# A change to a kernel

A Trainium2 kernel in Tile. Each change is traced through the code before it is run; then its result is given, and at the end why.

## The inputs

From the reference program:

~~~python
kernel_name = 'mk_perceiver_d1_seqx_r2_420c5b'
~~~

The reference program's inputs, by name, type and shape:

~~~text
x: float32 [8, 64, 512]
ctx_1024: float32 [8, 1601, 512]
L0_xattn_Wq: float32 [512, 512]
L0_xattn_Wk: float32 [512, 512]
L0_xattn_Wv: float32 [512, 512]
L0_xattn_gru_wih: float32 [1536, 512]
L0_xattn_gru_whh: float32 [1536, 512]
L0_xattn_gru_bih: float32 [1536]
L0_xattn_gru_bhh: float32 [1536]
L0_xattn_slot_norm_w: float32 [512]
L0_xattn_input_norm_w: float32 [512]
L0_attn_Wqkv: float32 [1536, 512]
L0_attn_bqkv: float32 [1536]
L0_attn_Wo: float32 [512, 512]
L0_attn_bo: float32 [512]
L0_ffn_router_w: float32 [512, 8]
L0_ffn_router_b: float32 [8]
L0_ffn_routed_w1: float32 [8, 512, 256]
L0_ffn_routed_w3: float32 [8, 512, 256]
L0_ffn_routed_w2: float32 [8, 256, 512]
L0_ffn_shared_w1: float32 [2, 512, 256]
L0_ffn_shared_w3: float32 [2, 512, 256]
L0_ffn_shared_w2: float32 [2, 256, 512]
~~~

## The kernel

This version passes the check below.

~~~python
from contextlib import ExitStack
import concourse.bass as bass
import concourse.tile as tile
from concourse import mybir
from concourse.bass import ts
from concourse.masks import make_identity
from concourse._compat import with_exitstack
F32 = mybir.dt.float32
I32 = mybir.dt.int32
AF = mybir.ActivationFunctionType
ALU = mybir.AluOpType
AX = mybir.AxisListType
P = 128
D = 512
DC = D // P
B, S = 8, 64
NPAIR = B * S // P
M = 1601
MT = 12
TAIL = M - MT * P
NMT = MT + 1
ITERS = 3
HEADS, HD = 16, 32
E, E_SH, HF = 8, 2, 256
TOP = 2
DX = D + 2
NB_MOST = 12
NB = (TOP * B * S + E * (P - 1)) // P
RSQRT_SEED = 0x5F3759DF
GROUPS = ((0, 384), (384, 768), (768, 1152), (1152, M))
GW = max(hi - lo for lo, hi in GROUPS)
@with_exitstack
def perceiver_kernel(
    ctx: ExitStack,
    tc: tile.TileContext,
    x, ctxp, wq, wk, wv, wihT, whhT, bih, bhh, snw, inw,
    wqkvT, bqkv, woT, bo,
    rw, rb, w1, w3, w2, sw1, sw3, sw2,
    out,
):
    nc = tc.nc
    const = ctx.enter_context(tc.tile_pool(name="const", bufs=1))
    big = ctx.enter_context(tc.tile_pool(name="big", bufs=1))
    small = ctx.enter_context(tc.tile_pool(name="small", bufs=3))
    ps = ctx.enter_context(tc.tile_pool(name="ps", bufs=4, space=bass.MemoryType.PSUM))
    dram = ctx.enter_context(
        tc.tile_pool(name="dram", bufs=1, space=bass.MemoryType.DRAM)
    )
    phase = ctx.enter_context(ExitStack())
    def phase_pool(name):
        phase.close()
        return phase.enter_context(tc.tile_pool(name=name, bufs=1, reuse_waits="tile"))
    SLOTS = {"w": (7, NPAIR * DX), "nat": (5, 4 * D), "ctxT": (5, 4 * D)}
    def chunk(name, tag="w"):
        bufs, width = SLOTS[tag]
        return big.tile([P, width], F32, tag=tag, name=name, bufs=bufs)
    def chunk3(name, tag="w", a=DC):
        return chunk(name, tag)[:, :2048].rearrange("p (a f) -> p a f", a=a)
    def bank(name, tag="ring"):
        return ps.tile([P, 512], F32, tag=tag, name=name)
    copies = [0]
    def evacuate(dst, src):
        copies[0] += 1
        if copies[0] % 2:
            nc.vector.tensor_copy(dst, src)
        else:
            nc.scalar.copy(dst, src)
    def rsqrt(dst, v, n, name):
        nc.vector.tensor_scalar(
            dst.bitcast(I32), v.bitcast(I32), 1, None, ALU.logical_shift_right
        )
        nc.vector.tensor_scalar(
            dst.bitcast(I32), dst.bitcast(I32), -1.0, float(RSQRT_SEED), ALU.mult, ALU.add
        )
        t = small.tile([P, 2 * NMT], F32, tag="newton", name=f"newton_{name}")[:, :n]
        for _ in range(3):
            nc.vector.tensor_mul(t, dst, dst)
            nc.vector.scalar_tensor_tensor(t, t, -0.5, v, ALU.mult, ALU.mult)
            nc.vector.scalar_tensor_tensor(dst, t, 1.5, dst, ALU.add, ALU.mult)
    ident = const.tile([P, P], F32, name="ident")
    make_identity(nc, ident)
    def transpose4(src, name, rows=P, tag="ring"):
        pt = bank(f"tr_{name}", tag).rearrange("p (c m) -> p c m", c=DC)
        for c in range(DC):
            nc.tensor.transpose(pt[:, c, :rows], src[:rows, ts(c, P)], ident[:rows, :rows])
        return pt[:, :, :rows]
    xall = const.tile([P, NPAIR, D], F32, name="xall")
    def queue(dst, src):
        return tc.keep_in_program_order(nc.sync.dma_start(dst, src))
    def load_w(src, j, name, eng=None, dst=None):
        t = chunk3(name) if dst is None else dst
        issue = eng if eng is queue else eng.dma_start
        issue(t, src[:, ts(j, 512)].rearrange("(c p) f -> p c f", p=P))
        return t
    wq_s, wk_s = chunk3("wq", "nat"), chunk3("wk", "nat")
    for c in range(DC):
        nc.scalar.dma_start(wq_s[:, c, :], wq[ts(c, P), :])
        queue(wk_s[:, c, :], wk[ts(c, P), :])
    snw_s = const.tile([P, DC], F32, name="snw_s")
    inw_s = const.tile([P, DC], F32, name="inw_s")
    with nc.allow_non_contiguous_dma(reason="two short vectors onto partitions"):
        nc.gpsimd.dma_start(snw_s, snw.rearrange("(c p) -> p c", p=P))
        nc.gpsimd.dma_start(inw_s, inw.rearrange("(c p) -> p c", p=P))
    queue(xall, x.rearrange("(t p) d -> p t d", p=P))
    qscale = const.tile([P, DC], F32, name="qscale")
    nc.vector.tensor_scalar_mul(qscale, inw_s, float(D) ** -0.5)
    rw_s = const.tile([P, DC, E], F32, name="rw_s")
    nc.gpsimd.dma_start(rw_s, rw.rearrange("(c p) e -> p c e", p=P))
    wih_s = [chunk3("wih_0"), chunk3("wih_1")]
    wvv = load_w(wv, 0, "wv", queue)
    load_w(wihT, 0, "wih_0", queue, wih_s[0])
    rb_b = const.tile([P, E], F32, name="rb_b")
    nc.gpsimd.dma_start(rb_b, rb.partition_broadcast(P))
    ones = const.tile([P, 1], F32, name="ones")
    nc.gpsimd.memset(ones, 1.0)
    def matmul4(dst, lhsT, rhs, start=True, stop=True):
        for c in range(DC):
            nc.tensor.matmul(
                dst, lhsT=lhsT(c), rhs=rhs(c),
                start=start and c == 0, stop=stop and c == DC - 1,
            )
    pw = [bank(f"pwqk_{dc}") for dc in range(DC)]
    for c in range(DC):
        for dc in range(DC):
            nc.tensor.matmul(
                pw[dc], lhsT=wq_s[:, c, ts(dc, P)], rhs=wk_s[:, c, :],
                start=c == 0, stop=c == DC - 1,
            )
    def layernorm(src, name, n=1):
        mv = small.tile([P, NPAIR, 2], F32, tag="mv", name=f"mv_{name}")
        for i in range(n):
            st = small.tile([P, 6], F32, tag="bnst", name=f"bnst_{name}_{i}")
            nc.vector.bn_stats(st, src[:, i, :])
            nc.vector.bn_aggr(mv[:, i, :], st)
        v = small.tile([P, NPAIR], F32, tag="lnv", name=f"lnv_{name}")[:, :n]
        r = small.tile([P, NPAIR], F32, tag="lnr", name=f"lnr_{name}")[:, :n]
        nc.vector.tensor_scalar_add(v, mv[:, :n, 1], 1e-5)
        rsqrt(r, v, n, f"ln_{name}")
        return mv, r
    def normalised(dst, src, mv, r, i):
        nc.vector.tensor_scalar(
            dst, src, mv[:, i, 0:1], r[:, i : i + 1], ALU.subtract, ALU.mult
        )
    mv0, r0 = layernorm(xall, "in", NPAIR)
    kept = [
        [
            dram.tile([P, DC * (hi - lo)], F32, name=f"kept_{b}_{g}")
            for g, (lo, hi) in enumerate(GROUPS)
        ]
        for b in range(B)
    ]
    rms_of, inv_of = {}, {}
    lead = [(t, it) for t in (0, 2) for it in range(ITERS)]
    trail = [(t, it) for t in (1, 3) for it in range(ITERS)]
    stages = [("X", lead[0]), ("Y", lead[0])]
    for n in range(len(trail)):
        both = trail[n : n + 1] + lead[n + 1 : n + 2]
        stages += [("X", u) for u in both] + [("Y", u) for u in both]
    tiles = {}
    held = {"nat": 0, "tail": 0, "ctxT": 0}
    plan = {"nat": [], "tail": [], "ctxT": []}
    BUFS = {"nat": SLOTS["nat"][0], "tail": 2, "ctxT": SLOTS["ctxT"][0]}
    for pos, (half, (t, it)) in enumerate(stages):
        if half == "Y" or it == 0:
            for k in range(3):
                for j in range(2):
                    plan["nat"].append((pos, ("row", half, t, it, j, k)))
            for j in range(2):
                plan["tail"].append((pos, ("row", half, t, it, j, 3)))
        if half == "X":
            for g in range(len(GROUPS)):
                for j in range(2):
                    plan["ctxT"].append((pos, ("col" if it else "made", half, t, it, j, g)))
    def load(key):
        kind, half, t, it, j, k = key
        b, name = 2 * t + j, f"{2 * t + j}_{k}_{half}{it}"
        if kind == "col":
            lo, hi = GROUPS[k]
            ct = chunk(f"pT_{name}", "ctxT")[:, : DC * (hi - lo)]
            queue(ct, kept[b][k])
            tiles[key] = ct.rearrange("p (c m) -> p c m", c=DC)
        elif k < 3:
            c = chunk(f"pn_{name}", "nat").rearrange("p (a f) -> p a f", a=4)
            src = ctxp[b, : MT * P, :].rearrange("(p i) d -> p i d", i=MT)
            queue(c, src[:, 4 * k : 4 * k + 4, :])
            tiles[key] = c
        else:
            tl = big.tile([P, D], F32, tag="tail", name=f"tail_{name}", bufs=BUFS["tail"])
            queue(tl[:TAIL], ctxp[b, MT * P :, :])
            tiles[key] = tl
    def pump():
        while True:
            ready = [
                (q[0][0], tag) for tag, q in plan.items()
                if q and q[0][1][0] != "made" and held[tag] < BUFS[tag]
            ]
            if not ready:
                return
            tag = min(ready)[1]
            held[tag] += 1
            load(plan[tag].pop(0)[1])
    def done(tag, n=1):
        held[tag] -= n
        pump()
    def row_tile(half, t, it, j, i):
        c = tiles[("row", half, t, it, j, i // 4)]
        return c[:, i % 4, :] if i < MT else c[:TAIL]
    def row_used(i):
        if i % 4 == 3:
            done("nat")
        elif i == MT:
            done("tail")
    def prepare(t):
        ss = small.tile([P, NMT, 2], F32, tag="pss", name=f"pss_{t}", bufs=4)
        nc.gpsimd.memset(ss, 0.0)
        for g, (lo, hi) in enumerate(GROUPS):
            for j in range(2):
                b = 2 * t + j
                key = plan["ctxT"].pop(0)[1]
                assert key == ("made", "X", t, 0, j, g)
                held["ctxT"] += 1
                ct = chunk(f"pT_{b}_{g}_a", "ctxT")[:, : DC * (hi - lo)]
                c3 = ct.rearrange("p (c m) -> p c m", c=DC)
                for i in range(lo // P, (hi + P - 1) // P):
                    src = row_tile("X", t, 0, j, i)
                    k = src.shape[0]
                    junk = work.tile([P, D], F32, tag="junk", name=f"junk_{b}_{i}")
                    nc.scalar.activation(
                        junk[:k], src, AF.Square, accum_out=ss[:k, i, j : j + 1]
                    )
                    evacuate(
                        c3[:, :, i * P - lo : i * P - lo + k],
                        transpose4(src, f"p_{b}_{i}", k, "gate"),
                    )
                    row_used(i)
                nc.gpsimd.dma_start(kept[b][g], ct)
                tiles[key] = c3
            yield g
        v = small.tile([P, NMT, 2], F32, tag="pv", name=f"pv_{t}", bufs=2)
        nc.vector.tensor_scalar(v, ss, 1.0 / D, 1e-6, ALU.mult, ALU.add)
        ri = const.tile([P, NMT, 2], F32, name=f"inv_{t}")
        flat = "p i j -> p (i j)"
        rsqrt(ri.rearrange(flat), v.rearrange(flat), 2 * NMT, f"p_{t}")
        rms = const.tile([P, NMT, 2], F32, name=f"rms_{t}")
        nc.vector.tensor_mul(rms, v, ri)
        inv_of[t], rms_of[t] = ri, rms
    bq_t = const.tile([P, 3 * HEADS], F32, name="bq_t")
    b_i = const.tile([P, 3 * D], F32, name="b_i")
    b_hn = const.tile([P, D], F32, name="b_hn")
    nc.gpsimd.dma_start(b_i, bih.partition_broadcast(P))
    nc.gpsimd.dma_start(b_hn, bhh[2 * D :].partition_broadcast(P))
    work = phase_pool("slot_work")
    held["nat"] = 2
    pump()
    load_w(wihT, 1, "wih_1", queue, wih_s[1])
    wih_2 = []
    for c, tag in enumerate(("r", "z", "sT", "quT")):
        w = work.tile([P, D], F32, tag=tag, name=f"wih_2_{c}", bufs=1 if c < 2 else 2)
        queue(w, wihT[ts(c, P), 2 * D :])
        wih_2.append(w)
    wqk = chunk3("wqk")
    for dc in range(DC):
        if dc % 2:
            nc.vector.tensor_scalar_mul(wqk[:, dc, :], pw[dc], snw_s[:, dc : dc + 1])
        else:
            nc.scalar.mul(wqk[:, dc, :], pw[dc], snw_s[:, dc : dc + 1])
    b_h = work.tile([P, NMT * P], F32, tag="wide", name="b_h", bufs=3)[:, : 2 * D]
    nc.gpsimd.dma_start(b_h, bhh[: 2 * D].partition_broadcast(P))
    nc.vector.tensor_add(b_i[:, : 2 * D], b_i[:, : 2 * D], b_h)
    slots_of, sT_of = {}, {}
    def attend(t, it, first=lambda g: None):
        n = f"{t}_{it}"
        slots = slots_of[t]
        sT = work.tile([P, DC, P], F32, tag="sT", name=f"sT_{n}", bufs=2)
        nc.vector.tensor_copy(sT, transpose4(slots, f"s_{n}"))
        sT_of[t] = sT
        ss = small.tile([P, 1], F32, tag="sss", name=f"sss_{n}")
        junk = work.tile([P, D], F32, tag="junk", name=f"junk_{n}")
        nc.scalar.activation(junk, slots, AF.Square, accum_out=ss)
        nc.vector.tensor_scalar(ss, ss, 1.0 / D, 1e-6, ALU.mult, ALU.add)
        ri = small.tile([P, 1], F32, tag="sri", name=f"sri_{n}")
        pq = bank(f"pq_{n}")
        matmul4(pq, lambda c: sT[:, c, :], lambda c: wqk[:, c, :])
        q = work.tile([P, D], F32, tag="nat", name=f"q_{n}", bufs=2)
        nc.scalar.copy(q, pq)
        rsqrt(ri, ss, 1, f"s_{n}")
        qT = work.tile([P, DC, P], F32, tag="quT", name=f"qT_{n}", bufs=2)
        nc.vector.tensor_mul(
            qT, transpose4(q, f"q_{n}"), qscale.unsqueeze(2).to_broadcast([P, DC, P])
        )
        raw = work.tile([P, NMT * P], F32, tag="wide", name=f"raw_{n}", bufs=3)
        for g, (lo, hi) in enumerate(GROUPS):
            first(g)
            sc = bank(f"sc_{n}_{g}")[:, : hi - lo]
            cols = [tiles[("col" if it else "made", "X", t, it, j, g)] for j in range(2)]
            for c in range(DC):
                for j in range(2):
                    nc.tensor.matmul(
                        sc[j * S : (j + 1) * S, :],
                        lhsT=qT[:, c, ts(j, S)], rhs=cols[j][:, c, :],
                        start=c == 0, stop=c == DC - 1,
                    )
            done("ctxT", 2)
            nc.scalar.mul(raw[:, lo:hi], sc, ri)
        e = work.tile([P, NMT * P], F32, tag="wide", name=f"e_{n}", bufs=3)
        mx = small.tile([P, 2 * NMT], F32, tag="mx", name=f"mx_{n}")
        sm = small.tile([P, 2 * NMT], F32, tag="sm", name=f"sm_{n}")
        inv = inv_of[t].rearrange("p i j -> p (i j)")
        rms = rms_of[t].rearrange("p i j -> p (i j)")
        part = work.tile([P, P], F32, tag="part", name=f"part_{n}", bufs=2)
        for lo in range(0, NMT, 4):
            hi = min(lo + 4, NMT)
            k = P if lo < MT else TAIL
            pt = bank(f"tr_e_{n}_{lo}")[:k, : (hi - lo) * P]
            for i in range(lo, hi):
                nc.tensor.transpose(pt[:, ts(i - lo, P)], raw[:, i * P : i * P + k], ident)
            r, w = slice(2 * lo, 2 * hi), 2 * (hi - lo)
            def rows3(v):
                return v.rearrange("p (r k) -> p r k", k=S)
            def wide(v):
                return v[:k, r].unsqueeze(2).to_broadcast([k, w, S])
            ee = rows3(e[:k, lo * P : hi * P])
            mxr, smr = mx[:k, r], sm[:k, r]
            nc.vector.reduce_max(mxr, rows3(pt), axis=AX.X)
            nc.vector.tensor_sub(ee, rows3(pt), wide(mx))
            nc.vector.tensor_mul(ee, ee, wide(inv))
            nc.scalar.activation(ee, ee, AF.Exp)
            nc.vector.reduce_sum(smr, ee, axis=AX.X)
            nc.vector.reciprocal(smr, smr)
            nc.vector.tensor_mul(smr, smr, inv[:k, r])
            nc.vector.tensor_mul(ee, ee, wide(sm))
            prod = raw[:k, lo * P : hi * P]
            nc.gpsimd.tensor_mul(rows3(prod), ee, wide(rms))
            if hi - lo > 1:
                nc.gpsimd.tensor_add(prod[:, : 2 * P], prod[:, : 2 * P], prod[:, 2 * P :])
                one = part if lo == 0 else prod[:, :P]
                nc.gpsimd.tensor_add(one, prod[:, :P], prod[:, P : 2 * P])
            if lo:
                nc.gpsimd.tensor_add(part[:k], part[:k], prod[:, :P])
        return e.rearrange("p (i k) -> p i k", k=P), part
    def recur(t, it):
        n = f"{t}_{it}"
        banks = [bank(f"{g}_{n}", "gate") for g in ("pr", "pz", "phn", "pxn")]
        for j, pg in enumerate(banks[:3]):
            matmul4(
                pg, lambda c: sT_of[t][:, c, :], lambda c: whh_s[j][:, c, :], stop=j == 2
            )
        return banks
    def update(t, it, att, banks=None):
        n = f"{t}_{it}"
        e, part = att
        slots = slots_of[t]
        H = D // 2
        pu, rs = bank(f"pu_{n}"), bank(f"rs_{n}")
        for i in range(NMT):
            k = P if i < MT else TAIL
            for j in range(2):
                nc.tensor.matmul(
                    pu[j * S : (j + 1) * S, :],
                    lhsT=e[:k, i, ts(j, S)], rhs=row_tile("Y", t, it, j, i),
                    start=i == 0, stop=i == MT,
                )
                row_used(i)
        tc.keep_in_program_order(
            nc.tensor.matmul(rs[:, :1], lhsT=part, rhs=ones, start=True, stop=True)
        )
        pr, pz, phn, pxn = banks or recur(t, it)
        cs = small.tile([P, 1], F32, tag="cs", name=f"cs_{n}")
        nc.vector.tensor_scalar_add(cs, rs[:, :1], 1e-6)
        nc.vector.reciprocal(cs, cs)
        upd = work.tile([P, D], F32, tag="nat", name=f"upd_{n}", bufs=2)
        nc.vector.tensor_scalar_mul(upd[:, :H], pu[:, :H], cs)
        nc.scalar.mul(upd[:, H:], pu[:, H:], cs)
        uT = work.tile([P, DC, P], F32, tag="quT", name=f"uT_{n}", bufs=2)
        nc.vector.tensor_copy(uT, transpose4(upd, f"u_{n}"))
        for j, pg in enumerate((pr, pz, pxn)):
            matmul4(
                pg, lambda c: uT[:, c, :], lambda c: wvi[j][:, c, :], start=j == 2
            )
        r = work.tile([P, D], F32, tag="r", name=f"r_{n}")
        z = work.tile([P, D], F32, tag="z", name=f"z_{n}")
        new = work.tile([P, D], F32, tag="slots", name=f"slots_{t}_{it + 1}", bufs=4)
        nc.vector.tensor_add(new, phn, b_hn)
        nc.vector.tensor_add(r, pr, b_i[:, :D])
        nc.scalar.activation(r, r, AF.Tanh, scale=0.5)
        nc.vector.tensor_add(z, pz, b_i[:, D : 2 * D])
        nc.scalar.activation(z, z, AF.Tanh, scale=0.5)
        nc.vector.scalar_tensor_tensor(new, r, 1.0, new, ALU.add, ALU.mult)
        nc.vector.scalar_tensor_tensor(r, new, 0.5, pxn, ALU.mult, ALU.add)
        nc.vector.tensor_add(r, r, b_i[:, 2 * D :])
        nc.scalar.activation(r, r, AF.Tanh)
        nc.vector.tensor_sub(new, slots, r)
        nc.vector.scalar_tensor_tensor(new, z, 1.0, new, ALU.add, ALU.mult)
        nc.vector.scalar_tensor_tensor(new, new, 0.5, r, ALU.mult, ALU.add)
        slots_of[t] = new
        if it == ITERS - 1:
            add = nc.vector if (t, it) == trail[-1] else nc.gpsimd
            add.tensor_add(xall[:, t, :], xall[:, t, :], new)
    wvi = [chunk3(f"wvi_{j}") for j in range(3)]
    whh_s = []
    def fold_values(j):
        for dc in range(DC):
            pw = bank(f"pwvi_{j}_{dc}")
            matmul4(
                pw, lambda c: wvv[:, c, ts(dc, P)],
                lambda c: wih_s[j][:, c, :] if j < 2 else wih_2[c],
            )
            nc.scalar.mul(wvi[j][:, dc, :], pw, inw_s[:, dc : dc + 1])
    def start_group(g):
        if g % 2:
            return
        for n in (g, g + 1):
            next(columns)
            if g == 0:
                fold_values(n)
        if g == 0:
            whh_s.extend(load_w(whhT, j, f"whh_{j}", queue) for j in range(2))
        if g:
            for _ in columns:
                pass
    att = {}
    for pos, (half, (t, it)) in enumerate(stages[:-1]):
        if pos == 1:
            fold_values(2)
            whh_s.append(load_w(whhT, 2, "whh_2", queue))
        if half == "Y":
            update(t, it, att.pop(t))
            continue
        if it == 0:
            slots_of[t] = work.tile([P, D], F32, tag="slots", name=f"slots_{t}_0", bufs=4)
            normalised(slots_of[t], xall[:, t, :], mv0, r0, t)
            columns = prepare(t)
            if pos == 0:
                done("nat", 2)
                att[t] = attend(t, it, start_group)
                continue
            for _ in columns:
                pass
        att[t] = attend(t, it)
    NI = 8
    A = 4
    scale = float(HD) ** -0.5
    bq_n = work.tile([P, DX], F32, tag="junk", name="bq_n")[: 3 * HEADS, :P]
    bq_n = bq_n.rearrange("n (q c) -> n q c", q=4)
    for q in range(4):
        queue(bq_n[:, q, :], bqkv.rearrange("(n c) -> n c", c=HD))
    wqkv_s = [
        load_w(wqkvT, j, f"wqkv_{j}", queue, chunk3(f"wqkv_{j}", "ctxT")) for j in range(3)
    ]
    wo_s = load_w(woT, 0, "wo", queue, chunk3("wo", "ctxT"))
    pb = bank("tr_bq")
    nc.tensor.transpose(
        pb[:, : 3 * HEADS], bq_n.rearrange("n q c -> n (q c)"), ident[: 3 * HEADS, : 3 * HEADS]
    )
    nc.vector.tensor_copy(bq_t, pb[:, : 3 * HEADS])
    heads_of, vn_of, psc_of, po_of = {}, {}, {}, {}
    def attn_qkv(t, mv, r, i, tag):
        hx = work.tile([P, D], F32, tag="nat", name=f"ha_{t}", bufs=2)
        normalised(hx, xall[:, t, :], mv, r, i)
        hT = work.tile([P, DC, P], F32, tag="quT", name=f"haT_{t}", bufs=2)
        nc.scalar.copy(hT, transpose4(hx, f"ha_{t}"))
        heads = chunk(f"heads_{t}", tag)
        tr = []
        for j in range(3):
            pp = bank(f"pqkv_{t}_{j}")
            matmul4(pp, lambda c: hT[:, c, :], lambda c: wqkv_s[j][:, c, :])
            blk = work.tile([P, D], F32, tag="slots", name=f"qkvT_{t}_{j}", bufs=4)
            nc.vector.transpose(blk, pp)
            re = heads[:, ts(j, D)].rearrange("p (i g a) -> p i g a", i=NI, a=A)
            bias = bq_t[:, ts(j, HEADS)].unsqueeze(2).unsqueeze(3)
            nc.gpsimd.tensor_add(
                re.rearrange("p i g a -> p g i a"),
                blk.rearrange("p (g i a) -> p g i a", g=HEADS, a=A),
                bias.to_broadcast([P, HEADS, NI, A]),
            )
            tr.append(re.rearrange("p i g a -> p i (g a)"))
        pv = bank(f"pv_{t}").rearrange("p (i c) -> p i c", i=4)
        for ip in range(4):
            nc.tensor.transpose(
                pv[:, ip, :], tr[2][:, 2 * ip : 2 * ip + 2, :].rearrange("p i s -> p (i s)"),
                ident,
            )
        if t % 2 == 0:
            wide = work.tile([P, NMT * P], F32, tag="wide", name=f"vn_{t}", bufs=3)
            vn_of[t], vn_of[t + 1] = (
                wide[:, ts(h, D)].rearrange("p (i c) -> p i c", i=4) for h in range(2)
            )
        nc.scalar.copy(vn_of[t], pv)
        heads_of[t] = tr
    def attn_scores(tp):
        psc = [
            bank(f"psc_{tp}_{q}", "gate").rearrange("p (i t) -> p i t", t=64) for q in range(4)
        ]
        for h in range(2):
            qT, kT, _ = heads_of[2 * tp + h]
            for i in range(NI):
                for q in range(4):
                    r = slice(q * 32, (q + 1) * 32)
                    nc.tensor.matmul(
                        psc[q][h * 64 : h * 64 + 64, i, :],
                        lhsT=qT[r, i, :], rhs=kT[r, i, :], start=True, stop=True,
                    )
        psc_of[tp] = psc
    def attn_softmax(tp):
        psc = psc_of[tp]
        po = po_of[tp] = [
            bank(f"po_{tp}_{par}").rearrange("p (h s) -> p h s", h=2) for par in range(2)
        ]
        for q in range(4):
            mx = small.tile([P, NI], F32, tag="amx", name=f"amx_{tp}_{q}", bufs=2)
            nc.vector.reduce_max(mx, psc[q], axis=AX.X)
            e = work.tile([P, NI, 64], F32, tag="sT", name=f"ae_{tp}_{q}", bufs=2)
            nc.vector.tensor_sub(e, psc[q], mx.unsqueeze(2).to_broadcast([P, NI, 64]))
            nc.scalar.activation(e, e, AF.Exp, scale=scale)
            sm = small.tile([P, NI], F32, tag="asm", name=f"asm_{tp}_{q}", bufs=2)
            nc.vector.reduce_sum(sm, e, axis=AX.X)
            nc.vector.reciprocal(sm, sm)
            nc.vector.tensor_mul(e, e, sm.unsqueeze(2).to_broadcast([P, NI, 64]))
            pt = bank(f"pat_{tp}_{q}").rearrange("p (i s) -> p i s", i=4)
            for ip in range(4):
                nc.tensor.transpose(
                    pt[:, ip, :],
                    e[:, 2 * ip : 2 * ip + 2, :].rearrange("p i s -> p (i s)"),
                    ident,
                )
            eT = work.tile([P, 4, P], F32, tag="nat", name=f"aeT_{tp}_{q}", bufs=2)
            nc.scalar.copy(eT, pt)
            for ip in range(4):
                for h in range(2):
                    for par in range(2):
                        r = slice(par * 64, par * 64 + 64)
                        nc.tensor.matmul(
                            po[par][q * 32 : q * 32 + 32, h, ts(ip, 64)],
                            lhsT=vn_of[2 * tp + h][r, ip, ts(q, 32)],
                            rhs=eT[r, ip, ts(h, 64)],
                            start=True, stop=True,
                        )
    def attn_out(tp):
        po = po_of[tp]
        for h in range(2):
            t = 2 * tp + h
            oT = work.tile([P, HEADS, 4, 2, A], F32, tag="slots", name=f"oT_{t}", bufs=4)
            for par in range(2):
                copy = (nc.vector.tensor_copy, nc.scalar.copy)[par]
                copy(
                    oT[:, :, :, par, :].rearrange("p g i a -> p i g a"),
                    po[par][:, h, :].rearrange("p (i g a) -> p i g a", i=4, a=A),
                )
            on = work.tile([P, D], F32, tag="nat", name=f"on_{t}", bufs=2)
            nc.vector.transpose(on, oT.rearrange("p g i r a -> p (g i r a)"))
            onT = work.tile([P, DC, P], F32, tag="quT", name=f"onT_{t}", bufs=2)
            nc.scalar.copy(onT, transpose4(on, f"on_{t}"))
            pp = bank(f"pwo_{t}")
            matmul4(pp, lambda c: onT[:, c, :], lambda c: wo_s[:, c, :])
            nc.vector.tensor_add(xall[:, t, :], pp, xall[:, t, :])
    NT = NPAIR * P
    HC = HF // P
    lg = const.tile([P, NPAIR, E], F32, name="lg")
    def load_expert(n, tags, wa, wb, wc, behind=lambda inst: inst):
        up = chunk3(f"up_{n}", tags[0])
        behind(queue(up[:, :, :HF], wa.rearrange("(c p) f -> p c f", p=P)))
        queue(up[:, :, HF:], wb.rearrange("(c p) f -> p c f", p=P))
        dn = chunk(f"dn_{n}", tags[1])[:, : HC * D].rearrange("p (c f) -> p c f", c=HC)
        queue(dn, wc.rearrange("(c p) f -> p c f", p=P))
        return up, dn
    def ffn_norm(tp):
        mv, r = layernorm(xall[:, 2 * tp : 2 * tp + 2, :], f"ffn_{tp}", 2)
        for h in range(2):
            t = 2 * tp + h
            normalised(rows_h[:, t, :D], xall[:, t, :], mv, r, h)
            nc.scalar.copy(hT[:, :, ts(t, P)], transpose4(rows_h[:, t, :D], f"hf_{t}"))
            nc.gpsimd.tensor_copy(rows_of[1][:, t, :D], rows_h[:, t, :D])
        for h in range(2):
            t = 2 * tp + h
            pl = bank(f"pl_{t}")
            matmul4(pl[:, :E], lambda c: hT[:, c, ts(t, P)], lambda c: rw_s[:, c, :])
            nc.vector.tensor_add(lg[:, t, :], pl[:, :E], rb_b)
    def gated(dst, th, pa, pb):
        nc.scalar.activation(th, pa, AF.Tanh, scale=0.5)
        nc.vector.scalar_tensor_tensor(th, th, 1.0, pa, ALU.add, ALU.mult)
        nc.vector.scalar_tensor_tensor(dst, th, 0.5, pb, ALU.mult, ALU.mult)
    def shared_up(e, tp, tags):
        up = shared[e][0]
        n = f"s{e}_{tp}"
        cols = ts(tp, 2 * P)
        g = chunk(f"g_{n}", tags[1])[:, :D] if tags[1] in SLOTS else work.tile(
            [P, D], F32, tag=tags[1], name=f"g_{n}", bufs=3
        )
        g = g.rearrange("p (c m) -> p c m", c=HC)
        for hc in range(HC):
            pab = bank(f"pab_{n}_{hc}")
            pa, pb = pab[:, : 2 * P], pab[:, 2 * P :]
            matmul4(pa, lambda c: up[:, c, ts(hc, P)], lambda c: hT[:, c, cols])
            matmul4(pb, lambda c: up[:, c, ts(HC + hc, P)], lambda c: hT[:, c, cols])
            th = work.tile([P, D], F32, tag=tags[0], name=f"th_{n}_{hc}")[:, : 2 * P]
            gated(g[:, hc, :], th, pa, pb)
        return g
    def shared_down(e, tp, g, at=lambda add: add()):
        dn = shared[e][1]
        for h in range(2):
            t = 2 * tp + h
            py = bank(f"py_s{e}_{tp}_{h}")
            for hc in range(HC):
                nc.tensor.matmul(
                    py, lhsT=g[:, hc, ts(h, P)], rhs=dn[:, hc, :],
                    start=hc == 0, stop=hc == HC - 1,
                )
            at(lambda t=t, py=py: tc.keep_in_program_order(
                nc.vector.tensor_add(xall[:, t, :], py, xall[:, t, :])
            ))
    mv, r = layernorm(xall[:, :2, :], "att_01", 2)
    attn_qkv(0, mv, r, 0, "w")
    attn_qkv(1, mv, r, 1, "ctxT")
    update(*trail[-1], att.pop(trail[-1][0]))
    attn_scores(0)
    mv, r = layernorm(xall[:, 2:3, :], "att_2")
    attn_qkv(2, mv, r, 0, "nat")
    bo_b = big.tile([P, D], F32, tag="tail", name="bo_b", bufs=BUFS["tail"])
    queue(bo_b, bo.partition_broadcast(P))
    for t in range(3):
        nc.gpsimd.tensor_add(xall[:, t, :], xall[:, t, :], bo_b)
    xbuf = dram.tile([NB * P, DX], F32, name="xbuf")
    back = dram.tile([TOP * NPAIR * P, D], F32, name="back")
    zeros = work.tile([P, DX], F32, tag="junk", name="zeros")
    nc.gpsimd.memset(zeros, 0.0)
    nc.gpsimd.memset(zeros[:, D : D + 1].bitcast(I32), TOP * NPAIR * P)
    tc.keep_in_program_order(nc.gpsimd.dma_start(
        xbuf.rearrange("(b p) d -> p b d", p=P),
        zeros.unsqueeze(1).to_broadcast([P, NB, DX]),
    ))
    hT = chunk3("hT")
    rows_of = []
    for i in range(TOP):
        rows = chunk(f"rows_{i}")[:, : NPAIR * DX].rearrange("p (t d) -> p t d", d=DX)
        nc.gpsimd.iota(
            rows[:, :, D].bitcast(I32), pattern=[[P, NPAIR]], base=i * NPAIR * P,
            channel_multiplier=1,
        )
        rows_of.append(rows)
    rows_h = rows_of[0]
    shared = [
        load_expert(f"s{e}", ("w", "nat"), sw1[e], sw3[e], sw2[e]) for e in range(E_SH)
    ]
    room = big.tile([P, D], F32, tag="tail", name="room", bufs=BUFS["tail"])
    taken = [0]
    def part_of(*shape):
        n = shape[0] * shape[-1] if len(shape) > 1 else shape[0]
        lo = taken[0]
        taken[0] += n
        v = room[:, lo : lo + n]
        return v.rearrange("p (t e) -> p t e", e=shape[-1]) if len(shape) > 1 else v
    before, every, numbers = part_of(P), part_of(P), part_of(NB)
    rank, base = part_of(NPAIR, E), part_of(NPAIR, E)
    sums = [part_of(E + E) for _ in range(4)]
    nc.gpsimd.memset(room, 0.0)
    nc.gpsimd.memset(before, 1.0)
    nc.gpsimd.affine_select(
        out=before, in_=before, compare_op=ALU.is_ge, fill=0.0, base=-1,
        pattern=[[1, P]], channel_multiplier=-1,
    )
    nc.gpsimd.memset(every, 1.0)
    for n in range(NB):
        nc.gpsimd.memset(numbers[:, n : n + 1], float(n))
    for e in range(E):
        nc.gpsimd.memset(rank[:, :, e : e + 1], float(E - e))
    attn_softmax(0)
    mv, r = layernorm(xall[:, 3:4, :], "att_3")
    attn_qkv(3, mv, r, 0, "nat")
    nc.gpsimd.tensor_add(xall[:, 3, :], xall[:, 3, :], bo_b)
    attn_scores(1)
    attn_out(0)
    attn_softmax(1)
    ffn_norm(0)
    attn_out(1)
    g_00 = shared_up(0, 0, ("z", "nat"))
    ffn_norm(1)
    work = phase_pool("ffn_work")
    def const_tile(shape, name, dtype=F32):
        return work.tile(shape, dtype, tag=name, name=name)
    def e_tile(name):
        return const_tile([P, NPAIR, E], name)
    def row(name, dtype=F32):
        return const_tile([P, NPAIR], name, dtype)
    def wide(v):
        return v.unsqueeze(2).to_broadcast([P, NPAIR, E])
    hot, top = [], []
    left = lg
    for i in range(TOP):
        m = row(f"top{i}")
        nc.vector.reduce_max(m, left, axis=AX.X)
        o = e_tile(f"hot{i}")
        nc.vector.tensor_tensor(o, left, wide(m), ALU.is_equal)
        nc.vector.tensor_mul(o, o, rank)
        first = row(f"first{i}")
        nc.vector.reduce_max(first, o, axis=AX.X)
        nc.vector.tensor_tensor(o, o, wide(first), ALU.is_equal)
        hot.append(o)
        top.append(m)
        if i == 0:
            left = e_tile("left")
            nc.vector.scalar_tensor_tensor(left, o, -3.0e38, lg, ALU.mult, ALU.add)
    picked = e_tile("picked")
    nc.vector.tensor_add(picked, hot[0], hot[1])
    sums_00 = []
    shared_down(0, 0, g_00, sums_00.append)
    pc = bank("counts")
    flat = "p t e -> p (t e)"
    nc.tensor.matmul(
        pc[:, : NPAIR * E], lhsT=before, rhs=picked.rearrange(flat), start=True, stop=True
    )
    nc.tensor.matmul(
        pc[:, NPAIR * E : 2 * NPAIR * E], lhsT=every, rhs=picked.rearrange(flat),
        start=True, stop=True,
    )
    tot = e_tile("tot")
    nc.vector.tensor_copy(tot.rearrange(flat), pc[:, NPAIR * E : 2 * NPAIR * E])
    for t in range(1, NPAIR):
        nc.vector.tensor_add(base[:, t, :], base[:, t - 1, :], tot[:, t - 1, :])
    count = const_tile([P, E], "count")
    nc.vector.tensor_add(count, base[:, NPAIR - 1, :], tot[:, NPAIR - 1, :])
    blocks = sums[0][:, E:]
    nc.vector.tensor_scalar(blocks, count, 0.0, None, ALU.is_gt)
    for n in range(1, NT // P):
        nc.vector.scalar_tensor_tensor(
            blocks, count, float(n * P), blocks, ALU.is_gt, ALU.add
        )
    for i, shift in enumerate((1, 2, 4)):
        nc.vector.tensor_add(
            sums[i + 1][:, E:], sums[i][:, E:], sums[i][:, E - shift : 2 * E - shift]
        )
    end, begin = sums[3][:, E:], sums[3][:, E - 1 : 2 * E - 1]
    owner = const_tile([P, NB, E], "owner")
    nc.vector.tensor_tensor(
        owner, end.unsqueeze(1).to_broadcast([P, NB, E]),
        numbers.unsqueeze(2).to_broadcast([P, NB, E]), ALU.is_le,
    )
    own = const_tile([P, NB], "own")
    nc.vector.reduce_sum(own, owner, axis=AX.X)
    nc.vector.tensor_scalar(own, own, float(E - 1), None, ALU.min)
    own_i = const_tile([P, NB], "own_i", I32)
    nc.vector.tensor_copy(own_i, own)
    used = const_tile([P, 1], "used", I32)
    nc.vector.tensor_copy(used, end[:, E - 1 :])
    nc.vector.tensor_add(base.rearrange(flat), base.rearrange(flat), pc[:, : NPAIR * E])
    nc.vector.scalar_tensor_tensor(
        base, begin.unsqueeze(1).to_broadcast([P, NPAIR, E]), float(P), base,
        ALU.mult, ALU.add,
    )
    place = []
    for i in range(TOP):
        nc.vector.tensor_mul(hot[i], hot[i], base)
        at = row(f"at{i}")
        nc.vector.reduce_sum(at, hot[i], axis=AX.X)
        at_i = row(f"place{i}", I32)
        nc.vector.tensor_copy(at_i, at)
        place.append(at_i)
    g1, g2 = (rows[:, :, D + 1] for rows in rows_of)
    nc.vector.tensor_sub(g2, top[1], top[0])
    nc.scalar.activation(g2, g2, AF.Exp)
    nc.vector.tensor_scalar_add(g1, g2, 1.0)
    nc.vector.reciprocal(g1, g1)
    nc.vector.tensor_mul(g2, g2, g1)
    sent = []
    for t in range(NPAIR):
        for i in range(TOP):
            at = bass.IndirectOffsetOnAxis(ap=place[i][:, t : t + 1], axis=0)
            s = nc.gpsimd.indirect_dma_start(
                out=xbuf[:], out_offset=at, in_=rows_of[i][:, t, :], in_offset=None
            )
            if sent:
                tc.declare_no_dep(s.ins, group="sent", reason="rows of distinct places")
            tc.add_to_no_dep_group("sent", s.ins)
            sent.append(s)
    def behind(inst, those, reason="rows of the blocks"):
        for s in those:
            tc.add_manual_dep(
                inst.ins, s.ins.name,
                mybir.DependencyInfo(
                    mybir.DependencyClass.Sync, mybir.DependencyReason.DATA
                ),
                reason=reason,
            )
    def behind_sent(inst):
        behind(inst, sent)
    for add in sums_00:
        add()
    def block_up(n):
        xb = work.tile([P, DX], F32, tag="xb", name=f"xb_{n}", bufs=6)
        behind_sent(nc.gpsimd.dma_start(xb, xbuf[ts(n, P), :]))
        e = nc.sync.value_load(own_i[0:1, n : n + 1], min_val=0, max_val=E - 1)
        up, dn = load_expert(
            f"b{n}", ("ctxT", ("nat", "w")[n % 2]), *(w[bass.ds(e, 1)].rearrange("o d f -> (o d) f") for w in (w1, w3, w2)),
            *([behind_sent] if n == 1 else []),
        )
        xT = work.tile([P, DC, P], F32, tag="xT", name=f"xT_{n}", bufs=3)
        evacuate(xT, transpose4(xb[:, :D], f"xb_{n}"))
        pab = bank(f"pab_{n}", "gate")
        matmul4(pab, lambda c: xT[:, c, :], lambda c: up[:, c, :])
        th = work.tile([P, HF], F32, tag="thb", name=f"th_{n}", bufs=2)
        g = work.tile([P, HF], F32, tag="gb", name=f"g_{n}", bufs=2)
        gated(g, th, pab[:, :HF], pab[:, HF:])
        return xb, g, dn
    def block_down(n, xb, g, dn):
        pt = bank(f"tr_g_{n}")[:, :HF].rearrange("p (c m) -> p c m", c=HC)
        for c in range(HC):
            nc.tensor.transpose(pt[:, c, :], g[:, ts(c, P)], ident)
        gT = work.tile([P, HC, P], F32, tag="gT", name=f"gT_{n}", bufs=2)
        nc.vector.tensor_copy(gT, pt)
        py = bank(f"py_{n}", "gate")
        for c in range(HC):
            nc.tensor.matmul(
                py, lhsT=gT[:, c, :], rhs=dn[:, c, :], start=c == 0, stop=c == HC - 1
            )
        y = work.tile([P, D], F32, tag="y", name=f"y_{n}", bufs=3)
        nc.scalar.mul(y, py, xb[:, D + 1 :])
        s = nc.gpsimd.indirect_dma_start(
            out=back[:], in_=y, in_offset=None,
            out_offset=bass.IndirectOffsetOnAxis(ap=xb[:, D : D + 1].bitcast(I32), axis=0),
            bounds_check=TOP * NPAIR * P - 1, oob_is_err=False,
        )
        if n < NB_MOST:
            if returned:
                tc.declare_no_dep(s.ins, group="returned", reason="rows of distinct places")
            tc.add_to_no_dep_group("returned", s.ins)
            returned.append(s)
    returned = []
    later = []
    for e, tp in ((0, 1), (1, 0), (1, 1)):
        later.append((e, tp, shared_up(e, tp, ("th", "g"))))
        if e == 0:
            shared_down(*later.pop())
    def run_blocks(lo, hi):
        up_next = block_up(lo)
        for n in range(lo, hi):
            now = up_next
            if n + 1 < hi:
                up_next = block_up(n + 1)
            block_down(n, *now)
    run_blocks(0, 4)
    _, (total,) = nc.values_load_multi_w_load_instructions(
        used[0:1, 0:1], min_val=E, max_val=NB, bass_reorder=False
    )
    run_blocks(4, NB_MOST)
    with tc.If(total > NB_MOST):
        run_blocks(NB_MOST, NB)
    for part in later:
        shared_down(*part)
    for t in (1, 0, 3, 2):
        y2 = chunk(f"back_{t}", "ctxT")[:, : TOP * D].rearrange("p (i d) -> p i d", i=TOP)
        behind(
            queue(y2, back.rearrange("(i t p) d -> p t i d", t=NPAIR, p=P)[:, t]),
            returned, "results of the blocks",
        )
        parts = [y2[:, 0, :]]
        if t % 2:
            parts.append(y2[:, 1, :])
        else:
            nc.gpsimd.tensor_add(y2[:, 0, :], y2[:, 0, :], y2[:, 1, :])
        for y in parts:
            tc.keep_in_program_order(
                nc.vector.tensor_add(xall[:, t, :], xall[:, t, :], y)
            )
        nc.scalar.dma_start(out[ts(t, P), :], xall[:, t, :])
def kernel(**inputs):
    import numpy as np
    import concourse.bacc as bacc
    from concourse.bass_utils import run_bass_kernel_spmd as run
    given = {k: np.asarray(v) for k, v in inputs.items()}
    xa = {k[len("L0_xattn_"):]: v for k, v in given.items() if k.startswith("L0_xattn_")}
    at = {k[len("L0_attn_"):]: v for k, v in given.items() if k.startswith("L0_attn_")}
    ff = {k[len("L0_ffn_"):]: v for k, v in given.items() if k.startswith("L0_ffn_")}
    def by_kind(w):
        return np.moveaxis(w.reshape(HEADS, 3, HD, -1), 1, 0).reshape(w.shape)
    arrays = {
        "x": given["x"].reshape(B * S, D),
        "ctxp": given["ctx_1024"],
        "wq": xa["Wq"], "wk": xa["Wk"], "wv": xa["Wv"],
        "wihT": xa["gru_wih"].T, "whhT": xa["gru_whh"].T,
        "bih": xa["gru_bih"], "bhh": xa["gru_bhh"],
        "snw": xa["slot_norm_w"], "inw": xa["input_norm_w"],
        "wqkvT": by_kind(at["Wqkv"]).T, "bqkv": by_kind(at["bqkv"]),
        "woT": at["Wo"].T, "bo": at["bo"],
        "rw": ff["router_w"], "rb": ff["router_b"],
        "w1": ff["routed_w1"], "w3": ff["routed_w3"], "w2": ff["routed_w2"],
        "sw1": ff["shared_w1"], "sw3": ff["shared_w3"], "sw2": ff["shared_w2"],
    }
    arrays = {k: np.ascontiguousarray(v) for k, v in arrays.items()}
    nc = bacc.Bacc("TRN2", target_bir_lowering=False, num_devices=1)
    args = [
        nc.dram_tensor(f"in_{k}", v.shape, mybir.dt.from_np(v.dtype), kind="ExternalInput").ap()
        for k, v in arrays.items()
    ]
    out = nc.dram_tensor("out", (B * S, D), F32, kind="ExternalOutput").ap()
    with tile.TileContext(nc) as tc:
        perceiver_kernel(tc, *args, out)
    r = run(nc, [{f"in_{k}": v for k, v in arrays.items()}], core_ids=[0])
    return np.asarray(r.results[0]["out"]).reshape(B, S, D)
~~~

## The check

Each version is built for the chip and then run in the instruction-level simulator with its race detector on. The run must end, and the outputs must be finite and agree with the reference within bounds. A version can fail by a data race, a semaphore race, a deadlock, NaN or inf, wrong values, a read of memory that it has not written, or a refusal by the build. The simulator fills memory that was never written with NaN and refuses most reads of bytes that still belong to an earlier tile. Tile gives a tile its slot at its first write; tiles of one tag take their slots in the order in which the code first writes them, while other ready work may be reordered; a deadlock over slots is found when the kernel is built.

## Change 1, to the kernel above

~~~diff
--- before.py
+++ after.py
@@ -152,10 +152,10 @@
     rms_of, inv_of = {}, {}
     lead = [(t, it) for t in (0, 2) for it in range(ITERS)]
     trail = [(t, it) for t in (1, 3) for it in range(ITERS)]
-    stages = [("X", lead[0]), ("Y", lead[0])]
-    for n in range(len(trail)):
-        both = trail[n : n + 1] + lead[n + 1 : n + 2]
-        stages += [("X", u) for u in both] + [("Y", u) for u in both]
+    stages = [("X", lead[0]), ("X", trail[0]), ("Y", lead[0])]
+    for n in range(1, len(lead)):
+        stages += [("X", lead[n]), ("Y", trail[n - 1]), ("X", trail[n]), ("Y", lead[n])]
+    stages.append(("Y", trail[-1]))
     tiles = {}
     held = {"nat": 0, "tail": 0, "ctxT": 0}
     plan = {"nat": [], "tail": [], "ctxT": []}
@@ -230,7 +230,7 @@
                     )
                     evacuate(
                         c3[:, :, i * P - lo : i * P - lo + k],
-                        transpose4(src, f"p_{b}_{i}", k, "gate"),
+                        transpose4(src, f"p_{b}_{i}", k, "ring" if t else "gate"),
                     )
                     row_used(i)
                 nc.gpsimd.dma_start(kept[b][g], ct)
@@ -268,7 +268,7 @@
     nc.gpsimd.dma_start(b_h, bhh[: 2 * D].partition_broadcast(P))
     nc.vector.tensor_add(b_i[:, : 2 * D], b_i[:, : 2 * D], b_h)
     slots_of, sT_of = {}, {}
-    def attend(t, it, first=lambda g: None):
+    def attend(t, it, first=lambda g: None, behind_q=lambda: None):
         n = f"{t}_{it}"
         slots = slots_of[t]
         sT = work.tile([P, DC, P], F32, tag="sT", name=f"sT_{n}", bufs=2)
@@ -281,6 +281,7 @@
         ri = small.tile([P, 1], F32, tag="sri", name=f"sri_{n}")
         pq = bank(f"pq_{n}")
         matmul4(pq, lambda c: sT[:, c, :], lambda c: wqk[:, c, :])
+        behind_q()
         q = work.tile([P, D], F32, tag="nat", name=f"q_{n}", bufs=2)
         nc.scalar.copy(q, pq)
         rsqrt(ri, ss, 1, f"s_{n}")
@@ -338,12 +339,14 @@
             if lo:
                 nc.gpsimd.tensor_add(part[:k], part[:k], prod[:, :P])
         return e.rearrange("p (i k) -> p i k", k=P), part
-    def recur(t, it):
+    def recur(t, it, js=(0, 1, 2), banks=None):
         n = f"{t}_{it}"
-        banks = [bank(f"{g}_{n}", "gate") for g in ("pr", "pz", "phn", "pxn")]
-        for j, pg in enumerate(banks[:3]):
+        if banks is None:
+            banks = [bank(f"{g}_{n}", "gate") for g in ("pr", "pz", "phn", "pxn")]
+        for j in js:
             matmul4(
-                pg, lambda c: sT_of[t][:, c, :], lambda c: whh_s[j][:, c, :], stop=j == 2
+                banks[j], lambda c: sT_of[t][:, c, :], lambda c: whh_s[j][:, c, :],
+                stop=j == 2,
             )
         return banks
     def update(t, it, att, banks=None):
@@ -397,7 +400,7 @@
             add = nc.vector if (t, it) == trail[-1] else nc.gpsimd
             add.tensor_add(xall[:, t, :], xall[:, t, :], new)
     wvi = [chunk3(f"wvi_{j}") for j in range(3)]
-    whh_s = []
+    whh_s, wvi_done = [], []
     def fold_values(j):
         for dc in range(DC):
             pw = bank(f"pwvi_{j}_{dc}")
@@ -411,20 +414,21 @@
             return
         for n in (g, g + 1):
             next(columns)
-            if g == 0:
+            if g == 0 and not wvi_done:
                 fold_values(n)
-        if g == 0:
+        if g == 0 and not wvi_done:
             whh_s.extend(load_w(whhT, j, f"whh_{j}", queue) for j in range(2))
         if g:
             for _ in columns:
                 pass
-    att = {}
+    att, begun = {}, {}
     for pos, (half, (t, it)) in enumerate(stages[:-1]):
         if pos == 1:
             fold_values(2)
+            wvi_done.append(True)
             whh_s.append(load_w(whhT, 2, "whh_2", queue))
         if half == "Y":
-            update(t, it, att.pop(t))
+            update(t, it, att.pop(t), begun.pop((t, it), None))
             continue
         if it == 0:
             slots_of[t] = work.tile([P, D], F32, tag="slots", name=f"slots_{t}_0", bufs=4)
@@ -432,11 +436,11 @@
             columns = prepare(t)
             if pos == 0:
                 done("nat", 2)
-                att[t] = attend(t, it, start_group)
-                continue
-            for _ in columns:
-                pass
-        att[t] = attend(t, it)
+            att[t] = attend(t, it, start_group)
+            continue
+        other = stages[pos + 1][1]
+        begun[other] = recur(*other, (0, 2))
+        att[t] = attend(t, it, behind_q=lambda: recur(*other, (1,), begun[other]))
     NI = 8
     A = 4
     scale = float(HD) ** -0.5
~~~

### Trace

1. Hunks in order.
- `stages`: a new order of the 24 half-stages; it drives `plan`, and so the order of loads into "nat", "tail" and "ctxT".
- `prepare`: transpose banks come from PSUM tag "ring" for t = 1, 2, 3 and stay on "gate" for t = 0.
- `attend`: a `behind_q` hook after the `pq` matmuls.
- `recur`: takes `js` and `banks`, so its three products can be issued in two parts on four "gate" banks.
- `wvi_done`: guards `fold_values` and the `whh` loads in `start_group`.
- Main loop: `start_group` serves every it == 0; otherwise `begun[other]` is opened before `attend` and finished inside it.

2. The stage list by hand. It starts X00, X10, Y00. Then n=1: X01, Y10, X11, Y01. n=2: X02, Y11, X12, Y02. n=3: X20, Y12, X30, Y20. n=4: X21, Y30, X31, Y21. n=5: X22, Y31, X32, Y22. Last Y32. That is 3 + 20 + 1 = 24, with each X before its own Y and each Y(t,it) before X(t,it+1). `stages[:-1]` drops Y32, which `update(*trail[-1], att.pop(trail[-1][0]))` runs later.

3. Is `stages[pos + 1]` always the Y that `begun` means? The X stages with it > 0 are X01→Y10, X11→Y01, X02→Y11, X12→Y02, X21→Y30, X31→Y21, X22→Y31, X32→Y22. All are followed by a Y, which pops the same key `(t, it)`. Y00, Y12, Y20 and Y32 get None and call the full `recur`. The lambda reading `other` runs inside the same iteration, before the name is rebound.

4. Does an early `recur` read the right `sT`? At X01, `recur(1,0,(0,2))` reads `sT_of[1]` = sT_1_0, written in X10. `behind_q` reads it again after sT_0_1 is created. Tag "sT" has 2 slots: sT_0_1 needs that of sT_0_0, whose last readers are the products in Y00, earlier in the code. At X11, sT_1_1 displaces sT_1_0, whose products were all issued during X01. At X20, sT_2_0 displaces sT_0_2, last read during X12, while sT_1_2 stays for Y12. At the end sT_3_2 survives until Y32; the `ae_` tiles of this tag come after it. No stale read follows.

5. Are the accumulation groups intact? The order becomes pr (4 matmuls), phn (4), `pq`, then pz (4), and in `update` pr and pz continue with `start=j == 2` false, while pxn starts afresh. Each bank call yields a full 2 KiB bank, so starting pz cannot clear pr's bits; the Trainium skill's PSUM page confines that clearing to the bank being written. The index survives: `banks[j]` with j = 2 is phn and uses `whh_s[2]`, `stop=j == 2`. The other operands are unchanged.

6. Can the "gate" banks block? From X01 to Y10 all four are held. `attend` for it > 0 uses only "ring". `prepare(0)` takes "gate" at pos 0, before any `recur`. The four banks for Y01 are asked for at X11, after Y10 in the code, whose reads of pr, pz, phn and pxn free them. At the end, Y22's banks are read before Y32's `recur`, and `attn_scores(0)` is after that.

7. Does "ring" for t ≥ 1 make a cycle with "ctxT"? The transposes of groups 2 and 3 need "ctxT" slots before their banks are emptied. Formerly all eight tiles were written ahead of the scores with 5 slots. Now `start_group(0)` makes groups 0 and 1 (4 tiles), the scores of both groups follow, each with `done("ctxT", 2)`, and `start_group(2)` makes groups 2 and 3. Every slot needed comes from scores and `kept` stores earlier in the code, whose "ring" banks are also earlier. So the waits point backwards.

8. Does the assertion on the popped key hold? Before X10, eight tiles were made and eight released: held is 0 and the front key is made/X/1/0. `pump` skips a "made" front. In X10's last group, after j = 1 is popped, held is 4 and `row_used` lets `pump` load one column tile of X01, making 5 of 5. Its source `kept[0][0]` was written in X00. `ct` was first written at i = 9, before that pump at i = 11. X20 is met with held 0, since X12 has consumed its columns. X30's last group can prefetch `kept[4][0]`, stored in X20.

9. "nat" and "tail": the plan is rebuilt from the same stage list, three chunks by two j per prepare or update, consumed in that order. Prepare needs at most k0 and k1 for both j before i = 3 releases k0, with 5 slots. The initial two held places are returned at pos 0 by `done("nat", 2)`, still before `attend`.

10. `start_group` for t = 1: `fold_values(2)` and `wvi_done.append(True)` run at pos 1 before `attend(1, 0, start_group)`, so there is no second fold. `whh_s` gets 0 and 1 at pos 0 and 2 at pos 1; the first `recur` is at pos 2. Tag "w" writes run wv, wih_0, wih_1, wqk, wvi_0, wvi_1, whh_0, whh_1, wvi_2, whh_2: seven slots, the last three from wih_0, wih_1 and wv after their folds. `wih_2` in "sT" and "quT" is read by that fold before sT_1_0 and qT_1_0 need the slots. In g = 2 the two `next` calls and the closing `for _ in columns` set `inv_of[t]` and `rms_of[t]` before `attend` reads them below the group loop.

11. "wide" has 3 slots: b_h, raw00, e00; raw10 takes b_h's, e10 takes raw00's. At X01, e00 is released by Y00, so raw01 and e01 stand beside e10. That is three at most throughout. "part" has two, one per open pair. "slots" has 4: at most a current state per open pair plus one new; the tail order slots_3_2, slots_2_3, then `qkvT` tiles leaves slots_3_2 holding one slot until Y32 and three to circulate.

12. Space is untouched: no tag gains a slot or width, and PSUM remains 4 + 4 banks. Each state update uses the same formula and operands. `evacuate` still alternates two engines that may read PSUM.

13. Weighing: the riskiest new access is the early pr/pz/phn products held over a whole `attend`. It closes by `begun.pop((t, it), None)` matching `stages[pos + 1][1]`, and by `attend` taking no "gate" bank. The next risk, a slot cycle through "ring", closes by making only two groups ahead of their scores. The forecast is that the run ends with the right values.

Verdict before the run: it passes the check (chance of passing: 89 in 100).

### Result

The version passed the check.

## Why change 1 passed

A near version deadlocked:

~~~text
DeadlockException: Deadlock detected!
Tile pT_3_2_a_849 (needed by I-857, InstTensorCopy from kernel.py::67) is waiting for a slot of tag 'ctxT' of pool 'big' (bufs=5); all of that tag's slots are held by pT_2_0_a_713, pT_2_1_a_765, pT_2_2_a_821, pT_3_0_a_739, pT_3_1_a_793.
Tile tr_p_2_10_888 (needed by I-889, InstMatmult from kernel.py::85) is waiting for a slot of tag 'ring' of pool 'ps' (bufs=4); all of that tag's slots are held by tr_p_2_9_880, tr_p_3_6_852, tr_p_3_7_860, tr_p_3_8_870.
[cut]
~~~

From that version to this one:

~~~diff
--- before.py
+++ after.py
@@ -401,5 +401,5 @@
             add.tensor_add(xall[:, t, :], xall[:, t, :], new)
     wvi = [chunk3(f"wvi_{j}") for j in range(3)]
-    whh_s = []
+    whh_s, wvi_done = [], []
     def fold_values(j):
         for dc in range(DC):
@@ -415,7 +415,7 @@
         for n in (g, g + 1):
             next(columns)
-            if g == 0:
+            if g == 0 and not wvi_done:
                 fold_values(n)
-        if g == 0:
+        if g == 0 and not wvi_done:
             whh_s.extend(load_w(whhT, j, f"whh_{j}", queue) for j in range(2))
         if g:
@@ -426,4 +426,5 @@
         if pos == 1:
             fold_values(2)
+            wvi_done.append(True)
             whh_s.append(load_w(whhT, 2, "whh_2", queue))
         if half == "Y":
@@ -436,14 +437,9 @@
             if pos == 0:
                 done("nat", 2)
-                att[t] = attend(t, it, start_group)
-                continue
-            for _ in columns:
-                pass
+            att[t] = attend(t, it, start_group)
+            continue
         other = stages[pos + 1][1]
-        behind_q = lambda: None
-        if it:
-            begun[other] = recur(*other, (0, 2))
-            behind_q = lambda: recur(*other, (1,), begun[other])
-        att[t] = attend(t, it, behind_q=behind_q)
+        begun[other] = recur(*other, (0, 2))
+        att[t] = attend(t, it, behind_q=lambda: recur(*other, (1,), begun[other]))
     NI = 8
     A = 4
~~~

The riskiest place is the first visit of t = 1, 2, 3: `prepare` makes eight "ctxT" tiles on five slots, and its transposes now draw on "ring", the tag `attend` needs for `tr_s`, `pq`, `tr_q` and the scores. `att[t] = attend(t, it, start_group)` keeps it right. Groups 0 and 1 (four tiles) are made, their scores run, and only then does `start_group(2)` make the other four; every awaited slot is freed by earlier code.

The near version ran `for _ in columns: pass` before `attend` for t > 0. Its message shows `pT_3_2_a_849` waiting while five t = 1 tiles hold "ctxT"; all four "ring" banks hold `tr_p` tiles. `tr_p_3_6` to `tr_p_3_8` must be emptied into that waiting tile; `tr_p_2_9` belongs to the still later group 3. The scores that would release "ctxT" come later and need "ring" themselves. That last link is read from the code, where `attend` takes its banks from the default tag "ring" after every `tr_p` bank; the message is cut and does not name them.

The kernel before the change also drained `columns` first for t > 0, but its transposes used "gate", leaving "ring" free for `attend`.

The deciding rule comes from the code's slot counts and order, with the message: tiles whose release needs later work must not fill the tag that work needs.

The trace in hindsight. The forecast was right. Step 7 decided it: two groups ahead of their scores is four tiles on five slots, and the waits point backwards. Step 13 ranked that risk second, behind the held products, though the near run broke there.

Step 6 is false in "From X01 to Y10 all four are held": `pxn` is first written by the `uT` matmuls in `update`, so at most three banks are held until then (two before `behind_q` writes pz). Its conclusion stands.

The stage list (24), the eight early pairs, the four None cases and the ten "w" writes on seven slots recount correctly. The pass settles the slot doubts of steps 6 to 11 for the build; it proves nothing about a chip, which was not run.

To carry over. When a change moves a producer's PSUM banks onto the tag its consumer uses, count how many output tiles the producer makes before the consumer's first release, and check that this fits the slots.
